# A change to a kernel

A Trainium2 kernel in raw Bass. Each change is traced through the code before it is run; then its result is given, and at the end why.

## The inputs

From the reference program:

~~~python
kernel_name = 'mk_decoder_preln_d4_seqx_r8_496d1c'
~~~

The reference program's inputs, by name, type and shape:

~~~text
x: float32 [16, 128, 128]
ctx_1024: float32 [16, 128, 128]
mask_Bx1x1xS2_bk0: bool [16, 1, 1, 128]
mask_BxSxS2_ff0: float32 [16, 128, 128]
L0_attn_W_qkv: float32 [128, 384]
L0_attn_b_qkv: float32 [384]
L0_attn_W_out: float32 [128, 128]
L0_attn_b_out: float32 [128]
L0_xattn_Wq: float32 [128, 128]
L0_xattn_Wk: float32 [128, 128]
L0_xattn_Wv: float32 [128, 128]
L0_xattn_Wo: float32 [128, 128]
L0_xattn_rel_bias: float32 [16, 32]
L0_ffn_n1_w: float32 [128]
L0_ffn_n2_w: float32 [128]
L0_ffn_wq: float32 [128, 128]
L0_ffn_wk: float32 [128, 128]
L0_ffn_wv: float32 [128, 128]
L0_ffn_wo: float32 [128, 128]
L0_ffn_qn_w: float32 [8]
L0_ffn_kn_w: float32 [8]
L0_ffn_gate_w: float32 [4, 128]
L0_ffn_e0_up: float32 [256, 128]
L0_ffn_e0_down: float32 [128, 256]
L0_ffn_e1_w1: float32 [256, 128]
L0_ffn_e1_w2: float32 [256, 128]
L0_ffn_e1_down: float32 [128, 256]
L0_ffn_e2_l1: float32 [256, 128]
L0_ffn_e2_l2: float32 [256, 256]
L0_ffn_e2_l3: float32 [256, 256]
L0_ffn_e2_l4: float32 [128, 256]
L0_ffn_e3_down: float32 [128, 128]
L0_ffn_e3_up: float32 [256, 128]
L0_ffn_e3_out: float32 [128, 256]
L1_attn_w_qkv: float32 [128, 3072]
L1_attn_w_out: float32 [1024, 128]
L1_attn_b_out: float32 [128]
L1_attn_w_th: float32 [16, 16]
L1_xattn_w_q: float32 [128, 128]
L1_xattn_b_q: float32 [128]
L1_xattn_w_k: float32 [128, 128]
L1_xattn_b_k: float32 [128]
L1_xattn_w_v: float32 [128, 128]
L1_xattn_b_v: float32 [128]
L1_xattn_w_o: float32 [128, 128]
L1_xattn_b_o: float32 [128]
L1_ffn_gate_w: float32 [64, 128]
L1_ffn_gate_bias: float32 [64]
L1_ffn_We_gate: float32 [64, 128, 64]
L1_ffn_We_up: float32 [64, 128, 64]
L1_ffn_We_down: float32 [64, 64, 128]
L1_ffn_Ws_gate: float32 [128, 64]
L1_ffn_Ws_up: float32 [128, 64]
L1_ffn_Ws_down: float32 [64, 128]
L2_attn_Wq: float32 [128, 1024]
L2_attn_Wk: float32 [128, 1024]
L2_attn_Wv: float32 [128, 1024]
L2_attn_Wo: float32 [1024, 128]
L2_attn_bo: float32 [128]
L2_xattn_ln_g: float32 [128]
L2_xattn_ln_b: float32 [128]
L2_xattn_cln_g: float32 [128]
L2_xattn_cln_b: float32 [128]
L2_xattn_Wq: float32 [128, 1024]
L2_xattn_Wkv: float32 [128, 128]
L2_xattn_Wout: float32 [1024, 128]
L2_xattn_W1: float32 [128, 1024]
L2_xattn_W2: float32 [512, 128]
L2_ffn_w_q: float32 [128, 512]
L2_ffn_w_k: float32 [128, 512]
L2_ffn_w_gate: float32 [128, 64]
L2_ffn_value_experts: float32 [8, 8, 128, 64]
L2_ffn_output_experts: float32 [8, 8, 64, 128]
L3_attn_Wq: float32 [128, 128]
L3_attn_bq: float32 [128]
L3_attn_Wk: float32 [128, 128]
L3_attn_bk: float32 [128]
L3_attn_Wv: float32 [128, 128]
L3_attn_bv: float32 [128]
L3_attn_Wo: float32 [128, 128]
L3_attn_bo: float32 [128]
L3_attn_gamma: float32 [128]
L3_attn_beta: float32 [128]
L3_xattn_wq: float32 [128, 128]
L3_xattn_bq: float32 [128]
L3_xattn_wk: float32 [128, 128]
L3_xattn_bk: float32 [128]
L3_xattn_wv: float32 [128, 128]
L3_xattn_bv: float32 [128]
L3_xattn_wo: float32 [128, 128]
L3_xattn_bo: float32 [128]
L3_ffn_gamma: float32 [128]
L3_ffn_beta: float32 [128]
L3_ffn_w_q: float32 [2048, 128]
L3_ffn_keys: float32 [8, 32, 2, 128]
L3_ffn_key_in: float32 [1024, 128]
L3_ffn_key_out: float32 [1024, 128]
~~~

## The kernel

This version passes the check below. Parts that the changes do not touch are left out, as marked.

~~~python
from contextlib import ExitStack
import concourse.bass as bass
from concourse import mybir
# ... lines 4 to 9 stand in the diff
P = 128
NB = 16
PAIRS = NB // 2
LN_EPS = 1e-5
# ... lines 14 to 16 left out
def unit_at(t, s, lag, per_body, units):
# ... lines 18 to 22 left out
def batch_at(t, s, lag, per_body):
    return unit_at(t, s, lag, per_body, 1)
# ... lines 25 to 36 left out
def wait(eng, sem, value):
    if not (isinstance(value, int) and value <= 0):
        eng.wait_ge(sem, value)
class Names:
# ... lines 41 to 43 left out
    def sb(self, name, shape, dt=F32):
        return self.ctx.enter_context(self.nc.sbuf_tensor(f"{self.layer}_{name}", shape, dt))
    def ps(self, name, shape=(P, 512), dt=F32):
        return self.ctx.enter_context(self.nc.psum_tensor(f"{self.layer}_{name}", list(shape), dt))
    def sem(self, name):
        s = self.nc.alloc_semaphore(f"{self.layer}_{name}")
        self.sems.append(s)
        return s
# ... lines 52 to 54 left out
class BankOrder:
    def __init__(self, units, phases):
        self.units, self.phases = units, phases
    def index(self, b, phase, i):
        _, lag, place = self.phases[phase]
        total = i
        for uses, other, at in self.phases:
# ... lines 62 to 66 left out
    def bank(self, b, r, phase, i):
# ... lines 68 to 72 left out
def normed(nc, layer, x, outT, consts, kinds=(("ln", LN_EPS),), z_out=None, gain=None, shift=None):
    GB = 4
    GROUPS = NB // GB
    with ExitStack() as ctx:
# ... lines 77 to 84 left out
        stats_ready = [m.sem(f"stats_ready{i}") for i in range(levels)]
        mv_ready = [m.sem(f"mv_ready{i}") for i in range(levels)]
        spread_ready = [m.sem(f"spread_ready{i}") for i in range(levels)]
        rstd_ready = [m.sem(f"rstd_ready{i}") for i in range(levels)]
        z_ready = [m.sem(f"z_ready{i}") for i in range(levels)]
        turned_full, out_ready = m.sem("turned_full"), m.sem("out_ready")
# ... lines 91 to 93 left out
        def _(dve):
# ... lines 95 to 101 left out
            def scaled(n, k, i):
# ... lines 103 to 105 left out
                for j in range(GB):
                    source = x[:, bass.ds(n * GB + j, 1), :].squeeze(1) if i == 0 else z[0][:, k, j, :]
                    if kinds[i][0] == "ln":
                        nc.vector.tensor_scalar(z[i][:, k, j, :], source, mv[i][:, k, j, 0:1], rstd[i][:, k, j:j + 1],
                                                ALU.subtract, ALU.mult).then_inc(z_ready[i], 1)
# ... lines 111 to 167 left out
        def _(act):
            def body(n0):
                for k in range(2):
                    n = n0 + k
                    act.wait_ge(turned_full, n + 1)
                    to = outT[:, bass.ds(n * GB * P, GB * P)]
                    if gain is not None:
                        nc.scalar.activation(to, turned[k][:, :], ACT.Identity, scale=gain,
                                             bias=shift if shift is not None else 0.0).then_inc(out_ready, 1)
                    else:
                        nc.scalar.copy(to, turned[k][:, :]).then_inc(out_ready, 1)
# ... lines 179 to 182 left out
def attention(nc, layer, qsrc, kvsrc, res, dest, w, consts, heads, dim, lens=None, scale=1.0, causal=False,
              bias=None, keep=None, gone=None, rms=None, kv_shared=False, skip=0, per_seq_mask=None, qscale=1.0, mixed=None,
              tokens_v=None):
    hu = min(heads, 4)
    units = heads // hu
    steps = max(units, 3)
    per = 2 * steps
    RING = min(4, 2 * units)
    kd = 32 if dim == 8 else dim
    groups = heads * kd // P
    kgroups = 1 if kv_shared else groups
    vheads = 1 if kv_shared else heads
    chunks = -(-heads * dim // P)
# ... lines 196 to 201 stand in the diff
        if heads == 1:
            return slice(0, P), 0
        if kd == 32:
# ... lines 205 to 211 stand in the diff
    TAKE, PV = TURN + 1, TURN + 2
    FLIPPED, BACK = PV + units, PV + units + 1
    NORM = BACK + 2 if flip else PV + 1
    DONE = BACK + 3 if flip else PV + units + (2 if units > 2 else 1)
# ... lines 216 to 218 left out
    if rms:
        uses = [("qk", 0, 1), ("spread", 0, 6), ("spread", 1, 7)]
    else:
        uses = [("q", i, 1) for i in range(-(-groups // 4))] + [("k", i, 2) for i in range(-(-kgroups // 4))]
# ... lines 223 to 226 left out
    if flip:
        uses += [("back", 0, BACK)]
    if project_out:
        uses += [("oT", i, DONE) for i in range(-(-chunks // 4))] + [("y", 0, Y)]
    last_k = [use for use in uses if use[0] in ("k", "spread")][-1]
    last_v = [use for use in uses if use[0] == "v"][-1:]
    last_src = sorted((use for use in uses if use[0] in ("q", "k", "v")), key=lambda use: use[2])[-1] if not rms else None
    with ExitStack() as ctx:
        m = Names(nc, ctx, layer)
# ... lines 236 to 243 stand in the diff
        if flip:
            flipped = m.sb("flipped", [P, 2, 4 * P])
            plain = m.sb("plain", [P, 2, units * FW])
        mx = m.sb("mx", [P, RING, hu])
# ... lines 248 to 255 left out
        if bias is not None:
            keeps = m.sb("keeps", [P, 2, P])
            gones = m.sb("gones", [P, 2, P])
            kb = m.sb("kb", [P, 2, heads, P])
        if per_seq_mask is not None:
            smask = m.sb("smask", [P, 2, P])
        if rms:
            qk = m.sb("qk", [P, 2, 2 * P])
# ... lines 264 to 268 left out
        S = [m.ps(f"S{i}") for i in range(2)]
        T = [m.ps(f"T{i}") for i in range(2)]
        O = [m.ps(f"O{i}") for i in range(2)]
        G = [m.ps(f"G{i}") for i in range(2)]
        src_ready = m.sem("src_ready")
        g_full, g_taken = m.sem("g_full"), m.sem("g_taken")
        s_full, added_ready, mx_ready, pr_ready = (m.sem(n) for n in ("s_full", "added_ready", "mx_ready", "pr_ready"))
# ... lines 276 to 283 stand in the diff
            "qk2_ready", "sum_ready", "ms_ready", "rms_ready", "qkn_ready", "wide_ready"))
        order = BankOrder(steps, [(1, lag, place) for place, (_, _, lag) in enumerate(uses)])
        late = max(lag for _, _, lag in uses)
        def g_index(b, use, now, behind=0):
            event = use[2] - now - behind * steps
            assert isinstance(b, int) or DEPTH + event > late - steps
            return order.index(b - behind, uses.index(use), 0)
        def g_bank(b, r, use):
# ... lines 292 to 295 left out
        def _(pool):
            if mixed is None:
# ... lines 298 to 301 left out
                nc.gpsimd.memset(v1[:, :, :, v_at + dim:v_at + dim + 1], 1.0).then_inc(preset, 1)
            if rms:
                nc.gpsimd.memset(wide[:, :, :, :, :], 0.0).then_inc(preset, 1)
            def step(t, s):
                if project_out and (it := batch_at(t, s, ADD, per)):
                    b, r = it.n, it.r
                    pool.wait_ge(g_taken, g_index(b, uses[-1], ADD) + 1)
# ... lines 309 to 311 left out
                if tokens_v is not None and (it := batch_at(t, s, SCORES + 2, per)):
                    b, r = it.n, it.r
                    wait(pool, o_full, (b - 1) * units)
                    nc.gpsimd.tensor_copy(v1[:, r, :, 0:dim], tokens_v[:, bass.ds(b, 1), :].squeeze(1).rearrange(
                        "p (h d) -> p h d", d=dim)).then_inc(v_ready, 1)
                if it := batch_at(t, s, 0, per):
# ... lines 318 to 320 left out
                    elif not isinstance(b, int) or b >= 2:
                        pool.wait_ge(g_full, g_index(b, last_src, 0, behind=2) + 1)
                    tok = bass.ds(b * P, P)
                    if keep is not None:
                        nc.gpsimd.tensor_tensor(skm[:, r, :], kvsrc[:, tok], keep[:, tok], ALU.mult)
                    if not rms:
                        nc.gpsimd.tensor_copy(skv[:, r, :], kvsrc[:, tok])
                    nc.gpsimd.tensor_copy(sq[:, r, :], qsrc[:, tok]).then_inc(src_ready, 1)
                if bias is not None and (it := batch_at(t, s, 2, per)):
                    b, r = it.n, it.r
                    tok = bass.ds(b * P, P)
                    nc.gpsimd.tensor_copy(gones[:, r, :], gone[:, tok])
# ... lines 333 to 344 stand in the diff
                    pool.wait_ge(ms_ready, b + 1)
                    nc.gpsimd.tensor_tensor(ms2[:, r, :], ms2[:, r, :], consts["mhalf"][:, 0:32],
                                            ALU.pow).then_inc(rms_ready, 1)
                if rms and (it := batch_at(t, s, ROOT + 5, per)):
                    b, r = it.n, it.r
                    if isinstance(b, int):
                        wait(pool, s_full, (b - 1) * units)
# ... lines 352 to 363 left out
        def _(pe):
            def scores(u, r):
                wait(pe, added_ready if added else pr_ready, u - 1)
                br, ur = r // units % 2, r % units
                bank = S[r % 2]
                if causal:
                    nc.tensor.matmul(bank[:, 0:hu * P], consts["identb"][:, :], consts["causal"][:, 0:hu * P],
                                     start=True, stop=False)
# ... lines 372 to 378 stand in the diff
                kind, i, lag = use
                if kind in ("q", "k", "qk") or kind == "v" and not rms:
                    pe.wait_ge(src_ready, b + 1)
                elif kind == "v":
                    pe.wait_ge(skv_ready, b + 1)
                elif kind == "spread":
                    pe.wait_ge(wide_ready, b * 2 + i + 1)
                elif kind == "back":
# ... lines 387 to 389 left out
                else:
                    pe.wait_ge(g_taken, g_index(b, uses[-2], Y) + 1)
                wait(pe, g_taken, g_index(b, use, lag) - 1)
                bank = g_bank(b, r, use)
# ... lines 394 to 399 left out
                    last = nc.tensor.matmul(bank[:, 0:2 * P], sq[:, r, :], w["qk"], start=True, stop=True)
# ... lines 401 to 426 left out
            def values(it, b):
                u, r = it.n, it.r
                br, ur = r // units % 2, r % units
                if ur == 0:
                    if tokens_v is None:
                        pe.wait_ge(g_taken, g_index(b, last_v[0], PV) + 1)
# ... lines 433 to 435 left out
                if mixed is not None:
                    bank = O[br][:, 0:P]
# ... lines 438 to 443 left out
                        nc.tensor.matmul(bank, mixed["first"], v1[:, br, heads, :], start=False, stop=False)
                        last = nc.tensor.matmul(bank, consts["ones"][0:1, :], w["bo"], start=False, stop=True)
                elif flip:
                    if ur == 0:
                        wait(pe, flipped_ready, b - 1)
                    for g in range(hu):
                        at = v_at - g * (dim + 1)
                        last = nc.tensor.matmul(O[br][0:FW, ur * P:(ur + 1) * P], v1[:, br, ur * hu + g, at:at + FW],
                                                prT[:, r % RING, g, :], start=(g == 0), stop=(g == hu - 1))
                else:
                    wait(pe, on_ready, u - 1)
                    for g in range(hu):
                        h = 0 if kv_shared else ur * hu + g
                        last = nc.tensor.matmul(O[r % 2][:, g * (dim + 1):(g + 1) * (dim + 1)], prT[:, r % RING, g, :],
                                                v1[:, br, h, :], start=True, stop=True)
# ... lines 459 to 467 stand in the diff
                    values(it, batch_at(t, s, PV, per).n if it.r % units == 0 else None)
                if it := unit_at(t, s, TURN, per, units):
                    u, r = it.n, it.r
                    pe.wait_ge(exp_ready if mixed is None else weight_ready, u + 1)
# ... lines 472 to 476 left out
                for use in uses:
                    if it := batch_at(t, s, use[2], per):
                        fill(it.n, it.r, use)
            skewed(pe, per, DEPTH, step)
        @block.scalar
        def _(act):
            def take(b, r, use):
                kind, i, lag = use
# ... lines 485 to 500 stand in the diff
                    wait(act, qkn_ready, b - 1)
                    last = nc.scalar.copy(qk[:, r, :], bank[:, 0:2 * P])
                elif kind == "v":
                    wait(act, o_full, (b - 1) * units)
                    n = min(512, vcols - 512 * i)
                    last = nc.scalar.copy(v1[:, r, 512 * i // vdim:(512 * i + n) // vdim, v_at:v_at + vdim],
                                          bank[:, 0:n].rearrange("p (h d) -> p h d", d=vdim))
                elif kind == "back":
                    wait(act, on_ready, b - 1)
                    last = nc.scalar.copy(plain[:, r, :].rearrange("p (j c) -> p j c", c=FW),
                                          bank[:, 0:units * P].rearrange("p (j c) -> p j c", c=P)[:, :, 0:FW])
                elif kind == "oT":
                    a, z = 4 * i, min(4 * i + 4, chunks)
                    last = nc.scalar.copy(onT[:, r, a:z, :], bank[:, 0:(z - a) * P].rearrange("p (c j) -> p c j", j=P))
                else:
# ... lines 516 to 521 stand in the diff
                        take(it.n, it.r, use)
                if it := unit_at(t, s, EXP, per, units):
                    u, r = it.n, it.r
                    act.wait_ge(pr_ready, u + 1)
                    nc.scalar.activation(pr[:, r % RING, :, :], pr[:, r % RING, :, :], ACT.Exp,
                                         scale=scale).then_inc(exp_ready, 1)
                if it := unit_at(t, s, TAKE, per, units):
# ... lines 529 to 531 left out
                    nc.scalar.copy(prT[:, r % RING, :, :], T[r % 2][:, 0:hu * P].rearrange("p (h j) -> p h j", h=hu)
                                   ).then_inc(prT_ready, 1)
                if flip and (it := batch_at(t, s, FLIPPED, per)):
                    b, r = it.n, it.r
                    act.wait_ge(o_full, (b + 1) * units)
                    act.wait_ge(cleared, 1)
                    nc.scalar.copy(flipped[0:FW, r, :], O[r][0:FW, 0:4 * P]).then_inc(flipped_ready, 1)
# ... lines 539 to 545 stand in the diff
                    row = bass.ds(b, 1)
                    nc.vector.tensor_tensor(dest[:, row, :].squeeze(1), res[:, row, :].squeeze(1), O[r][:, 0:P],
                                            ALU.add).then_inc(out_ready, 1)
                if it := unit_at(t, s, SOFT, per, units):
                    u, r = it.n, it.r
                    br, ur = r // units % 2, r % units
                    dve.wait_ge(s_full, u + 1)
                    wait(dve, t_full, u - RING + 1)
                    sc = S[r % 2][:, 0:hu * P].rearrange("p (h j) -> p h j", j=P)
                    if added:
# ... lines 556 to 561 stand in the diff
                                dve.wait_ge(mask_landed[br], masks_until(t, s))
                            term = smask[:, br, :].unsqueeze(1).to_broadcast([P, hu, P])
                        nc.vector.tensor_tensor(pr[:, r % RING, :, :], sc, term, ALU.add).then_inc(added_ready, 1)
                        dve.wait_ge(added_ready, u + 1)
# ... lines 566 to 568 left out
                    nc.vector.tensor_tensor(pr[:, r % RING, :, :], sc,
                                            mx[:, r % RING, :].unsqueeze(2).to_broadcast([P, hu, P]),
                                            ALU.subtract).then_inc(pr_ready, 1)
# ... lines 572 to 578 left out
                    nc.vector.tensor_scalar(rz[:, r % 2, :], rz[:, r % 2, :], mixed["rows"], None,
                                            ALU.mult).then_inc(added_up, 1)
# ... lines 581 to 584 left out
                if flip and (it := batch_at(t, s, NORM, per)):
                    b, r = it.n, it.r
                    dve.wait_ge(g_taken, g_index(b, uses[-3], NORM) + 1)
                    o = plain[:, r, :].rearrange("p (h d) -> p h d", d=dim + 1)
                    nc.vector.reciprocal(rz[:, r, :], o[:, :, dim]).then_inc(rz_ready, 1)
# ... lines 590 to 594 left out
                if mixed is None and not flip and (it := unit_at(t, s, NORM, per, units)):
                    u, r = it.n, it.r
                    br, ur = r // units % 2, r % units
                    dve.wait_ge(o_full, u + 1)
                    o = O[r % 2][:, 0:hu * (dim + 1)].rearrange("p (h d) -> p h d", d=dim + 1)
                    nc.vector.reciprocal(rz[:, r % 2, :], o[:, :, dim]).then_inc(rz_ready, 1)
# ... lines 601 to 603 left out
                    to = on[:, br, mine] if project_out else tokens_v[
                        :, bass.ds(batch_at(t, s - ur, NORM, per).n, 1), mine].squeeze(1)
                    dve.wait_ge(rz_ready, u + 1)
                    nc.vector.tensor_tensor(to.rearrange("p (h d) -> p h d", d=dim), o[:, :, 0:dim],
                        rz[:, r % 2, :].unsqueeze(2).to_broadcast([P, hu, dim]), ALU.mult).then_inc(on_ready, 1)
                if rms and (it := batch_at(t, s, ROOT, per)):
                    b, r = it.n, it.r
                    dve.wait_ge(g_taken, g_index(b, uses[0], ROOT) + 1)
                    nc.vector.tensor_tensor(qk2[:, r, :], qk[:, r, :], qk[:, r, :], ALU.mult).then_inc(qk2_ready, 1)
# ... lines 613 to 618 left out
                if rms and (it := batch_at(t, s, SPREAD, per)):
# ... lines 620 to 627 left out
                    wait(dve, s_full, (b - 1) * units)
# ... lines 629 to 640 left out
def relative_bias(nc, layer, bias, scratch, rel_biasT, buckets, mirror):
    heads = bias.shape[1]
    with ExitStack() as ctx:
# ... lines 644 to 648 left out
        near_full, near_ready, stored, read_back, turned_full = (m.sem(n) for n in (
# ... lines 650 to 660 left out
        def _(act):
            act.wait_ge(near_full, 1)
            nc.scalar.copy(by_distance[:, :], near[0:heads, 0:2 * P]).then_inc(near_ready, 1)
# ... lines 664 to 668 left out
        def _(sp):
# ... lines 670 to 672 left out
            rows = scratch[:, 0:P].unsqueeze(0)
            rows = bass.AP(tensor=scratch.tensor, offset=scratch.offset, ap=[[1, P], [2 * P, heads], [1, P]])
            sp.dma_start(skewed_rows[:, :, :], rows).then_inc(read_back, 16)
        block_ctx.close()
        m.clear()
def key_mask(nc, layer, raw, keep, gone, mask):
    with ExitStack() as ctx:
        m = Names(nc, ctx, layer)
        landed = m.sem("landed")
        block_ctx = ExitStack()
        block = block_ctx.enter_context(nc.Block())
        @block.sync
        def _(sp):
            sp.dma_start(raw[:, :], mask.partition_broadcast(P)).then_inc(landed, 16)
        @block.vector
        def _(dve):
            dve.wait_ge(landed, 16)
            nc.vector.tensor_copy(keep[:, :], raw[:, :])
            nc.vector.tensor_scalar(gone[:, :], raw[:, :], 1e9, -1e9, ALU.mult, ALU.add)
        block_ctx.close()
        m.clear()
def fold_heads(nc, layer, folded, w):
# ... lines 695 to 697 left out
    with ExitStack() as ctx:
# ... lines 699 to 701 left out
        mixed_ready, used, full = m.sem("mixed_ready"), m.sem("used"), m.sem("full")
# ... lines 703 to 730 left out
def token_logits(pe, nc, banks, aT, wT, experts, full):
    each = 512 // experts
    for b in range(NB):
        bank, at = divmod(b, each)
        last = nc.tensor.matmul(banks[bank][:, at * experts:(at + 1) * experts], aT[:, b * P:(b + 1) * P], wT,
                                start=True, stop=True)
    last.then_inc(full, 1)
def chain(dve, sem):
    count = [0]
    def link(ins):
        count[0] += 1
        ins.then_inc(sem, 1)
        dve.wait_ge(sem, count[0])
    return link
def grouped_gate(nc, layer, aT, wT, gate_bias, lower, combine):
    E, GR = 64, 8
    EG = E // GR
    with ExitStack() as ctx:
# ... lines 749 to 757 left out
        full, scores_ready, step_done, gone_ready = (m.sem(n) for n in ("full", "scores_ready", "step_done", "gone"))
# ... lines 759 to 815 left out
def top2_gate(nc, layer, aT, wT, lower, combine):
    E = 4
    with ExitStack() as ctx:
# ... lines 819 to 823 left out
        bank = m.ps("logits")
        full, ready, exp_ready, step_done = m.sem("full"), m.sem("ready"), m.sem("exp_ready"), m.sem("step_done")
# ... lines 826 to 835 left out
        def _(dve):
# ... lines 837 to 844 left out
            v.tensor_tensor(p[:, :, :], p[:, :, :], per_token(top), ALU.subtract).then_inc(ready, 1)
# ... lines 846 to 865 left out
def head_gates(nc, layer, aT, wT, order, combine):
    C, E = 64, 8
    with ExitStack() as ctx:
# ... lines 869 to 873 left out
        full, ready, step_done = m.sem("full"), m.sem("ready"), m.sem("step_done")
# ... lines 875 to 900 left out
def four_experts(nc, layer, aT, z1, x, w, consts, combine, skip):
# ... lines 902 to 927 left out
    with ExitStack() as ctx:
# ... lines 929 to 933 left out
        O = [m.ps(f"O{i}") for i in range(2)]
        h_full, act_took, dve_took, o_full, weighed_ready, summed_ready, base_ready, added = (m.sem(n) for n in (
# ... lines 936 to 1004 left out
        def _(pool):
            nc.gpsimd.tensor_tensor(x[:, :, :], x[:, :, :], z1[:, :, :], ALU.add).then_inc(base_ready, 1)
            pool.wait_ge(base_ready, 1)
            def body(n):
                for s in range(SUB):
                    b = n * SUB + s
                    pool.wait_ge(summed_ready, b + 1)
                    to = x[:, bass.ds(b, 1), skip:P].squeeze(1)
                    nc.gpsimd.tensor_tensor(to, to, summed[:, s % 2, :], ALU.add).then_inc(added, 1)
# ... lines 1014 to 1016 left out
def gated_ffn(nc, layer, aT, res, dest, w, consts, widths, combine=None, dim_f=64, given=None):
    units = len(widths)
    steps = max(units, 2)
    per = 2 * steps
# ... lines 1021 to 1031 left out
    with ExitStack() as ctx:
# ... lines 1033 to 1041 left out
        src_ready, pair_full, gate_ready, gated_ready, h_ready, t_full, hT_ready, down_done, out_ready = (
            m.sem(n) for n in ("src_ready", "pair_full", "gate_ready", "gated_ready", "h_ready", "t_full",
# ... lines 1044 to 1055 left out
        def _(pe):
            def step(t, s):
                if given is None and (it := unit_at(t, s, UP, per, units)):
                    u, r = it.n, it.r
                    br, ur = divmod(r, units)
# ... lines 1061 to 1067 left out
                if it := unit_at(t, s, DOWN, per, units):
                    u, r = it.n, it.r
                    br, ur = divmod(r, units)
# ... lines 1071 to 1074 left out
                    for c in range(chunks):
                        rows = min(P, widths[ur] - c * P)
# ... lines 1077 to 1095 left out
        def _(act):
            def step(t, s):
                if it := unit_at(t, s, TAKE, per, units):
# ... lines 1099 to 1102 left out
                    rows, chunks = min(P, n), -(-n // P)
# ... lines 1104 to 1113 left out
        def _(dve):
            def step(t, s):
# ... lines 1116 to 1121 left out
                if it := unit_at(t, s, GATED, per, units):
                    u, r = it.n, it.r
                    br, ur = divmod(r, units)
# ... lines 1125 to 1148 left out
def expert_values(nc, layer, aT, values, w, combine, heads):
# ... lines 1150 to 1152 left out
    per, ring = 2 * heads, 4
    OUT = 3
    with ExitStack() as ctx:
# ... lines 1156 to 1159 left out
        src_ready, full, weighed_ready = (m.sem(n) for n in ("src_ready", "full", "weighed_ready"))
# ... lines 1161 to 1171 left out
        def _(pe):
            def step(t, s):
                if it := unit_at(t, s, 1, per, heads):
                    u, r = it.n, it.r
                    br, h = divmod(r, heads)
# ... lines 1177 to 1205 left out
def linear_attention(nc, layer, aT, z, x, w, consts, eps=1e-6):
    HEADS, DIM = 16, 8
    steps = 4
    per = 2 * steps
    QKV, LOW, ELU, LENGTH, KNORM, KV, OWN = range(1, 8)
    ATT, ATT_T, PROJ, NORM, ROOT, OUT = range(8, 14)
    with ExitStack() as ctx:
        m = Names(nc, ctx, layer)
        src = m.sb("src", [P, 2, P])
        low = m.sb("low", [P, 2, 2 * P])
        qk = m.sb("qk", [P, 2, 2 * P])
# ... lines 1217 to 1230 left out
        (src_ready, qkv_full, low_ready, exp_ready, qk_ready, v_ready, k2_ready, length_ready, root_ready, kn_ready,
         kv_full, kv_ready, att_full, att_ready, y_full, y_ready, stats_ready, mv_ready, rstd_ready, n1_ready,
         n2_ready, n3_ready, eps_ready) = (m.sem(n) for n in names)
# ... lines 1234 to 1288 left out
        def _(act):
            def step(t, s):
                if it := batch_at(t, s, ATT_T, per):
# ... lines 1292 to 1294 left out
                    nc.scalar.copy(attT[:, r, :], Ap[r][:, 0:P]).then_inc(att_ready, 1)
                if it := batch_at(t, s, LOW, per):
                    b, r = it.n, it.r
                    act.wait_ge(low_ready, b + 1)
                    nc.scalar.activation(low[:, r, :], low[:, r, :], ACT.Exp).then_inc(exp_ready, 1)
                if it := batch_at(t, s, LENGTH, per):
# ... lines 1301 to 1303 left out
                    nc.scalar.copy(v[:, r, :], Q[r][:, 2 * P:3 * P]).then_inc(v_ready, 1)
            skewed(act, per, OUT, step)
        @block.vector
        def _(dve):
            def step(t, s):
                if it := batch_at(t, s, LOW, per):
                    b, r = it.n, it.r
                    dve.wait_ge(qkv_full, b + 1)
                    nc.vector.tensor_scalar(low[:, r, :], Q[r][:, 0:2 * P], 0.0, None, ALU.min).then_inc(low_ready, 1)
                if it := batch_at(t, s, OUT, per):
                    b, r = it.n, it.r
                    dve.wait_ge(rstd_ready, b + 1)
                    nc.vector.tensor_scalar(n1[:, r, :], y[:, r, :], mv[:, r, 0:1], spread[:, r:r + 1],
                                            ALU.subtract, ALU.mult).then_inc(n1_ready, 1)
# ... lines 1318 to 1322 left out
                    to = x[:, bass.ds(b, 1), :].squeeze(1)
# ... lines 1324 to 1368 left out
def batch_norm(nc, layer, aT, outT, gamma, beta, consts, eps):
    PART = 512
    parts = NB * P // PART
    with ExitStack() as ctx:
# ... lines 1373 to 1375 left out
        step_done, spread_ready, rstd_ready, gain_ready = (m.sem(n) for n in (
# ... lines 1377 to 1398 left out
def fold_keys(nc, layer, folded, wq, keysT, count, nk):
    with ExitStack() as ctx:
        m = Names(nc, ctx, layer)
        bank = m.ps("bank")
        full = m.sem("full")
# ... lines 1404 to 1417 left out
def expert_retrieval(nc, layer, zT, xnT, x, w, consts, room=None, heads=8, nk=32):
# ... lines 1419 to 1422 left out
    per = 2
    HALF = heads // 2
    SIM, RANK, TURN, HID, PROJ, OUT = 1, 2, 3, 4, 5, 6
    with ExitStack() as ctx:
# ... lines 1427 to 1455 left out
        (src_ready, sim_full, o_full, sims_ready, gelu_ready, chain_done, gless_ready, exp_ready, scaled_ready,
         outer_ready, weight_ready, wT_full, hw_ready, y_full, added, preset, inside_ready, shared_ready) = (m.sem(n) for n in names)
# ... lines 1458 to 1516 left out
        def _(act):
            def step(t, s):
# ... lines 1519 to 1523 left out
                if it := batch_at(t, s, SIM, per):
# ... lines 1525 to 1527 left out
                    nc.scalar.copy(sims[:, r, :, :], Sp[:, :].rearrange("p (g k) -> p g k", k=nk)).then_inc(sims_ready, 1)
# ... lines 1529 to 1536 left out
        def _(dve):
            v = nc.vector
            def step(t, s):
                if it := batch_at(t, s, OUT, per):
                    b, r = it.n, it.r
                    dve.wait_ge(y_full, b + 1)
                    to = x[:, bass.ds(b, 1), :].squeeze(1)
                    v.tensor_tensor(to, to, Yp[r][:, 0:P], ALU.add).then_inc(added, 1)
# ... lines 1545 to 1553 left out
                if it := batch_at(t, s, RANK, per):
# ... lines 1555 to 1578 left out
                    v.tensor_tensor(gless[:, :, :], gbest[:, :, :], gbest[:, :, 0:1].to_broadcast([P, heads, K]),
                                    ALU.subtract).then_inc(gless_ready, 1)
# ... lines 1581 to 1622 left out
def load(nc, pairs, layer="load"):
    ctx = ExitStack()
    m = Names(nc, ctx, layer)
    landed = m.sem("landed")
    with nc.Block() as block:
        @block.sync
        def _(sp):
            for to, src in pairs:
                sp.dma_start(to, src).then_inc(landed, 16)
# ... lines 1632 to 1656 left out
def decoder(nc, io, out):
    with ExitStack() as ctx:
        def sb(name, shape, dt=F32):
            return ctx.enter_context(nc.sbuf_tensor(name, shape, dt))
        x = sb("x", [P, NB, P])
# ... lines 1662 to 1667 stand in the diff
        landed = [nc.alloc_semaphore(f"weights{i}_landed") for i in range(2)]
        basics_landed = nc.alloc_semaphore("basics_landed")
        def fetch(stage):
            nc.sync.dma_start(halves[stage % 2][:, 0:columns(stage)], io[f"w_{STAGES[stage][0]}"]
                              ).then_inc(landed[stage % 2], 16)
        def begin(stage):
            with nc.Block() as block:
                @block.sync
                def _(sp):
                    if stage == 0:
                        basics = [(x[:, :, :], io["x"])] + [(t[:, :], io[n]) for n, t in consts.items()]
                        for to, src in basics:
                            sp.dma_start(to, src).then_inc(basics_landed, 16)
                        fetch(0)
                        sp.dma_start(ctxT[:, :], io["ctxT"]).then_inc(basics_landed, 16)
# ... lines 1683 to 1693 left out
        attention(nc, "L0a", zT, zT, x, x, w, consts, heads=1, dim=P, scale=float(P) ** -0.5)
        w = begin(1)
        with ExitStack() as own:
            def part(name, shape, dt=F32):
# ... lines 1698 to 1705 stand in the diff
            attention(nc, "L0x", zT, ctxT, x, x, w, consts, heads=16, dim=8, bias=bias[:, :, :], keep=keep, gone=gone)
        w = begin(2)
        with ExitStack() as own:
            z = own.enter_context(nc.sbuf_tensor("z_block", [P, NB, P], F32))
            combine = own.enter_context(nc.sbuf_tensor("combine4", [P, NB, 4], F32))
            eps = 1.1920929e-07
            normed(nc, "L0f_norm", x, zT, consts, kinds=[("ln", LN_EPS), ("rms", eps)], z_out=z, gain=w["n1"])
            attention(nc, "L0f", zT, zT, z, z, w, consts, heads=16, dim=8, scale=8.0 ** -0.5, causal=True,
                      rms=dict(eps=eps), skip=32)
# ... lines 1715 to 1738 left out
        with ExitStack() as own:
            cT = own.enter_context(nc.sbuf_tensor("cT", [P, NB * P], F32))
            with nc.sbuf_tensor("ctx_tokens", [P, NB, P], F32) as tokens:
# ... lines 1742 to 1781 left out
def kernel(**inputs):
# ... lines 1783 to 1788 left out
    def by_token(t):
        return t.transpose(1, 0, 2)
    def chunks(t):
# ... lines 1792 to 1798 stand in the diff
        u = v.shape[1]
        return v.reshape(t.shape[0], u // 2, 2, 4, 64).transpose(0, 1, 3, 2, 4).reshape(t.shape[0], -1)
    def every_row(t):
        return np.broadcast_to(t.reshape(1, -1), (P, t.size))
    def one_hot_buckets():
        distance = np.arange(2 * P) - (P - 1)
        far = np.abs(distance)
        large = 8 + (np.log(np.maximum(far, 1).astype(np.float32) / 8) / math.log(P / 8) * 8).astype(np.int32)
# ... lines 1807 to 1811 left out
    def cross(p, names, turn):
        q, k, v, o, bq, bk, bv, bo = (a[p + n] for n in names)
# ... lines 1814 to 1819 left out
    bq, bk, bv = np.split(a["L0_attn_b_qkv"], 3)
# ... lines 1821 to 1826 left out
    w["L0_ffn"] = {"qk": np.concatenate([f["wq"].T, f["wk"].T], 1), "v": f["wv"].T, "o": f["wo"].T,
                   "qkn": every_row(np.concatenate([np.tile(f["qn_w"], 16), np.tile(f["kn_w"], 16)])),
# ... lines 1829 to 1858 left out
    w["L3_attn"] = {"q": f["Wq"], "kv": np.concatenate([f["Wk"], f["Wv"]], 1), "o": f["Wo"], "bq": every_row(f["bq"]),
                    "bkv": np.concatenate([f["bk"], f["bv"]]), "bo": f["bo"], "gamma": every_row(f["gamma"]),
                    "beta": every_row(f["beta"]), "blocks": (i[:, None] // 8 == i[None, :] // 8).astype(np.float32)}
    w["L3_xattn"] = cross("L3_xattn_", ("wq", "wk", "wv", "wo", "bq", "bk", "bv", "bo"), False)
    w["L3_ffn"] = {"gamma": a["L3_ffn_gamma"][:, None], "beta": a["L3_ffn_beta"][:, None],
                   "wq": chunks(a["L3_ffn_w_q"]), "keysT": a["L3_ffn_keys"].transpose(3, 2, 0, 1).reshape(P, -1),
                   "key_inT": a["L3_ffn_key_in"].T, "key_out": chunks(a["L3_ffn_key_out"]),
                   "iota": every_row(np.arange(32, dtype=np.float32)),
                   "order": every_row(8 - np.arange(8, dtype=np.float32))}
# ... lines 1868 to 1874 stand in the diff
        "ident": np.eye(P, dtype=np.float32), "ones": np.ones((P, P), np.float32),
        "mhalf": np.full((P, 32), -0.5, np.float32), "identb": np.eye(P, dtype=bf16),
        "causal": np.tile(np.where(i[None, :] > i[:, None], -1e30, 0.0).astype(bf16), (1, 4)),
        "window": np.tile(np.where(seen, 0.0, -1e30).astype(bf16), (1, 4)),
    }
    for stage, (name, parts) in enumerate(STAGES):
        packed, at = np.zeros((P, columns(stage)), np.float32), 0
        for part, width in parts:
# ... lines 1883 to 1889 left out
    io = {n: nc.dram_tensor(f"in_{n}", t.shape, mybir.dt.from_np(t.dtype), kind="ExternalInput").ap()
# ... lines 1891 to 1895 left out
~~~

## The check

Each version is built for the chip and then run in the instruction-level simulator with its race detector on. The run must end, and the outputs must be finite and agree with the reference within bounds. A version can fail by a data race, a semaphore race, a deadlock, NaN or inf, wrong values, a read of memory that it has not written, or a refusal by the build. The simulator fills memory that was never written with NaN and refuses most reads of bytes that still belong to an earlier tile.

## Change 1, to the kernel above

~~~diff
--- before.py
+++ after.py
@@ -4,6 +4,7 @@
 ALU = mybir.AluOpType
 ACT = mybir.ActivationFunctionType
 F32 = mybir.dt.float32
+F32R = mybir.dt.float32r
 BF16 = mybir.dt.bfloat16
 I32 = mybir.dt.int32
 AX = mybir.AxisListType
@@ -196,6 +197,8 @@
     vcols = vheads * dim if mixed is None else (heads + 1) * P
     vdim = dim if mixed is None else P
     project_out = mixed is None and tokens_v is None
+    stacked = dim == 8 and not rms
+    BY_DVE = 6
     flip = dim == 8
     FW = 4 * (dim + 1)
     def place(u, g):
@@ -205,7 +208,7 @@
             return slice(32 * u, 32 * u + 32), g
         return slice(64 * (u % 2), 64 * (u % 2) + 64), (u // 2) * 4 + g
     ROOT, SPREAD = 3, 5
-    SCORES = 9 if rms else 4
+    SCORES = 9 if rms else 5 if stacked else 4
     SOFT = SCORES + 1
     EXP, WEIGH = SOFT + 1, SOFT + 2
     TURN = EXP + (1 if mixed is None else 2)
@@ -236,8 +239,10 @@
         sq = m.sb("sq", [P, 2, P])
         skv = m.sb("skv", [P, 2, P])
         skm = m.sb("skm", [P, 2, P]) if keep is not None else skv
-        qT = m.sb("qT", [P, 2, groups, P])
-        kT = m.sb("kT", [P, 2, kgroups, P])
+        qT = m.sb("qT", [P, 2, groups, P], F32R if stacked else F32)
+        kT = m.sb("kT", [P, 2, kgroups, P], F32R if stacked else F32)
+        raw = {kind: m.sb("raw_" + kind, [P, groups, P]) for kind in "qk"} if stacked else {}
+        high = m.sb("high", [P, groups, P]) if stacked else None
         v1 = m.sb("v1", [P, 2, heads + 1, P] if mixed is not None else
                   [P, 2, heads, FW + 3 * (dim + 1)] if flip else [P, 2, vheads, dim + 1])
         v_at = 3 * (dim + 1) if flip else 0
@@ -276,8 +281,10 @@
         exp_ready, t_full, prT_ready = m.sem("exp_ready"), m.sem("t_full"), m.sem("prT_ready")
         o_full, rz_ready, on_ready = m.sem("o_full"), m.sem("rz_ready"), m.sem("on_ready")
         out_ready, preset = m.sem("out_ready"), m.sem("preset")
+        own_step = m.sem("own_step")
         kb_step, kb_ready, mask_landed = m.sem("kb_step"), m.sem("kb_ready"), [m.sem("mask0"), m.sem("mask1")]
         v_ready = m.sem("v_ready")
+        parts_ready, half_ready, signed = m.sem("parts_ready"), m.sem("half_ready"), m.sem("signed")
         flipped_ready, skv_ready, cleared = m.sem("flipped_ready"), m.sem("skv_ready"), m.sem("cleared")
         weight_ready, added_up = m.sem("weight_ready"), m.sem("added_up")
         qk2_ready, sum_ready, ms_ready, rms_ready, qkn_ready, wide_ready = (m.sem(n) for n in (
@@ -333,12 +340,13 @@
                     nc.gpsimd.tensor_copy(keeps[:, r, :], keep[:, tok]).then_inc(kb_step, 1)
                     wait(pool, kb_step, b * 2 + 1)
                     wait(pool, added_ready, (b - 1) * units)
-                    nc.gpsimd.tensor_tensor(kb[:, r, :, :], bias,
-                                            keeps[:, r, :].unsqueeze(1).to_broadcast([P, heads, P]),
+                    some = [P, heads - BY_DVE, P]
+                    nc.gpsimd.tensor_tensor(kb[:, r, BY_DVE:, :], bias[:, BY_DVE:, :],
+                                            keeps[:, r, :].unsqueeze(1).to_broadcast(some),
                                             ALU.mult).then_inc(kb_step, 1)
                     pool.wait_ge(kb_step, b * 2 + 2)
-                    nc.gpsimd.tensor_tensor(kb[:, r, :, :], kb[:, r, :, :],
-                                            gones[:, r, :].unsqueeze(1).to_broadcast([P, heads, P]),
+                    nc.gpsimd.tensor_tensor(kb[:, r, BY_DVE:, :], kb[:, r, BY_DVE:, :],
+                                            gones[:, r, :].unsqueeze(1).to_broadcast(some),
                                             ALU.add).then_inc(kb_ready, 1)
                 if rms and (it := batch_at(t, s, ROOT + 1, per)):
                     b, r = it.n, it.r
@@ -372,7 +380,8 @@
                 for g in range(hu):
                     rows, c = place(ur, g)
                     kc = 0 if kv_shared else c
-                    last = nc.tensor.matmul(bank[:, g * P:(g + 1) * P], qT[rows, br, c, :], kT[rows, br, kc, :],
+                    a, z = qT[rows, br, c, :], kT[rows, br, kc, :]
+                    last = nc.tensor.matmul(bank[:, g * P:(g + 1) * P], a, z,
                                             start=not causal, stop=(g == hu - 1) or not causal)
                 last.then_inc(s_full, 1)
             def fill(b, r, use):
@@ -459,9 +468,13 @@
                 last.then_inc(o_full, 1)
             if mixed is None:
                 pe.wait_ge(preset, 2 if rms else 1)
+            if stacked:
+                pe.wait_ge(signed, 1)
             def step(t, s):
                 if it := unit_at(t, s, SCORES, per, units):
-                    if it.r % units == 0:
+                    if it.r % units == 0 and stacked:
+                        pe.wait_ge(parts_ready, batch_at(t, s, SCORES, per).n * 2 + 2)
+                    elif it.r % units == 0:
                         pe.wait_ge(g_taken, g_index(batch_at(t, s, SCORES, per).n, last_k, SCORES) + 1)
                     scores(it.n, it.r)
                 if it := unit_at(t, s, PV, per, units):
@@ -485,16 +498,20 @@
                 act.wait_ge(g_full, g_index(b, use, lag + 1) + 1)
                 bank = g_bank(b, r, use)
                 if kind in ("q", "k", "spread"):
-                    wait(act, s_full, (b - 1) * units)
+                    if stacked:
+                        wait(act, parts_ready, 2 * b - 1 if kind == "q" else 2 * b)
+                    else:
+                        wait(act, s_full, (b - 1) * units)
                     to, total = (kT, kgroups) if (kind, i) in (("k", i), ("spread", 1)) else (qT, groups)
                     first = 0 if kind == "spread" else 4 * i
                     past = min(first + 4, total)
+                    to = raw[kind][:, first:past, :] if stacked else to[:, r, first:past, :]
                     if "b" + kind in w:
                         for c in range(first, past):
-                            last = nc.scalar.activation(to[:, r, c, :], bank[:, (c % 4) * P:(c % 4 + 1) * P],
+                            last = nc.scalar.activation(to[:, c - first, :], bank[:, (c % 4) * P:(c % 4 + 1) * P],
                                                         ACT.Identity, bias=w["b" + kind][:, c:c + 1])
                     else:
-                        last = nc.scalar.activation(to[:, r, first:past, :],
+                        last = nc.scalar.activation(to,
                                                     bank[:, 0:(past - first) * P].rearrange("p (c j) -> p c j", j=P),
                                                     ACT.Copy, scale=qscale if kind == "q" else 1.0)
                 elif kind == "qk":
@@ -516,6 +533,8 @@
                     wait(act, out_ready, b - 1)
                     last = nc.scalar.copy(ysb[:, r, :], bank[:, 0:P])
                 last.then_inc(g_taken, 1)
+            if stacked:
+                act.wait_ge(signed, 1)
             def step(t, s):
                 for use in uses:
                     if it := batch_at(t, s, use[2] + 1, per):
@@ -539,7 +558,40 @@
             skewed(act, per, DEPTH, step)
         @block.vector
         def _(dve):
+            if stacked:
+                if "bk" in w:
+                    nc.vector.tensor_tensor(w["bk"], w["bk"], consts["signs"][:, 34:35].to_broadcast([P, groups]),
+                                            ALU.mult)
+                nc.vector.tensor_tensor(w["k"].rearrange("p (q c) -> p q c", c=32),
+                                        w["k"].rearrange("p (q c) -> p q c", c=32),
+                                        consts["signs"][:, 0:32].unsqueeze(1).to_broadcast([P, 4 * groups, 32]),
+                                        ALU.mult).then_inc(signed, 1)
+            def parts(b, r, kind, use, lag):
+                to, low = (qT, 32) if kind == "q" else (kT, 33)
+                dve.wait_ge(g_taken, g_index(b, use, lag) + 1)
+                wait(dve, s_full, (b - 1) * units)
+                wait(dve, parts_ready, 2 * b + (0 if kind == "q" else 1))
+                nc.vector.tensor_scalar(high[:, :, :].bitcast(I32), raw[kind][:, :, :].bitcast(I32), -4096, None,
+                                        ALU.bitwise_and).then_inc(half_ready, 1)
+                dve.wait_ge(half_ready, 2 * b + (1 if kind == "q" else 2))
+                nc.vector.scalar_tensor_tensor(to[:, r, :, :], raw[kind][:, :, :], consts["signs"][:, low:low + 1],
+                                               high[:, :, :], ALU.mult, ALU.subtract).then_inc(parts_ready, 1)
             def step(t, s):
+                if stacked:
+                    for kind, use in (("q", uses[0]), ("k", uses[1])):
+                        if it := batch_at(t, s, use[2] + 2, per):
+                            parts(it.n, it.r, kind, use, use[2] + 2)
+                if bias is not None and (it := batch_at(t, s, 3, per)):
+                    b, r = it.n, it.r
+                    dve.wait_ge(kb_step, b * 2 + 1)
+                    some = [P, BY_DVE, P]
+                    nc.vector.tensor_tensor(kb[:, r, 0:BY_DVE, :], bias[:, 0:BY_DVE, :],
+                                            keeps[:, r, :].unsqueeze(1).to_broadcast(some),
+                                            ALU.mult).then_inc(own_step, 1)
+                    dve.wait_ge(own_step, b * 2 + 1)
+                    nc.vector.tensor_tensor(kb[:, r, 0:BY_DVE, :], kb[:, r, 0:BY_DVE, :],
+                                            gones[:, r, :].unsqueeze(1).to_broadcast(some),
+                                            ALU.add).then_inc(own_step, 1)
                 if mixed is not None and (it := batch_at(t, s, ADD, per)):
                     b, r = it.n, it.r
                     dve.wait_ge(o_full, (b + 1) * units)
@@ -556,6 +608,7 @@
                         if bias is not None:
                             if ur == 0:
                                 dve.wait_ge(kb_ready, batch_at(t, s, SOFT, per).n + 1)
+                                dve.wait_ge(own_step, batch_at(t, s, SOFT, per).n * 2 + 2)
                             term = kb[:, br, ur * hu:(ur + 1) * hu, :]
                         else:
                             if ur == 0:
@@ -1662,6 +1715,7 @@
         zT = sb("zT", [P, NB * P])
         ctxT = sb("ctxT", [P, NB * P])
         consts = {"ident": sb("ident", [P, P]), "ones": sb("ones", [P, P]), "mhalf": sb("mhalf", [P, 32]),
+                  "signs": sb("signs", [P, 35]),
                   "identb": sb("identb", [P, P], BF16), "causal": sb("causal", [P, 4 * P], BF16),
                   "window": sb("window", [P, 4 * P], BF16)}
         halves = [sb(f"weights{i}", [P, max(columns(s) for s in range(i, len(STAGES), 2))]) for i in range(2)]
@@ -1698,8 +1752,8 @@
                 return own.enter_context(nc.sbuf_tensor(name, shape, dt))
             bias = part("bias", [P, 16, P])
             keep, gone = part("keep", [P, NB * P]), part("gone", [P, NB * P])
-            raw = part("raw_mask", [P, NB * P], I32)
-            key_mask(nc, "L0x_mask", raw, keep, gone, io["mask"])
+            with nc.sbuf_tensor("raw_mask", [P, NB * P], I32) as raw:
+                key_mask(nc, "L0x_mask", raw, keep, gone, io["mask"])
             relative_bias(nc, "L0x_bias", bias, nc.dram_tensor("by_distance", [16, 2 * P], F32, kind="Internal").ap(),
                           w["rel"][0:32, :], w["buckets"][0:32, :], w["mirror"])
             normed(nc, "L0x_norm", x, zT, consts)
@@ -1792,7 +1846,8 @@
         return t.reshape(-1, P, t.shape[1]).transpose(1, 0, 2).reshape(P, -1)
     def spread(t):
         o = np.zeros((t.shape[0], 4, 4, 32), t.dtype)
-        o[:, :, :, 0:8] = t.reshape(-1, 4, 4, 8).transpose(0, 2, 1, 3)
+        for copy in range(4):
+            o[:, :, :, 8 * copy:8 * copy + 8] = t.reshape(-1, 4, 4, 8).transpose(0, 2, 1, 3)
         return o.reshape(-1, 4 * P)
     def halves(t):
         v = t.reshape(t.shape[0], -1, 4, 64)
@@ -1868,7 +1923,12 @@
     block = (i - 1) // 16
     seen = (i[None, :] <= i[:, None]) & ((i[None, :] == 0) | (block[None, :] >= block[:, None] - 2))
     bf16 = ml_dtypes.bfloat16
+    copy = np.arange(P) % 32 // 8
+    sign = np.where((copy == 0) | (copy == 3), 1.0, -1.0).astype(np.float32)
+    signs = np.concatenate([every_row(sign[0:32]), (copy >= 2)[:, None], (copy % 2)[:, None], sign[:, None]],
+                           1).astype(np.float32)
     arrays = {
+        "signs": signs,
         "x": by_token(a["x"]), "ctx": by_token(a["ctx_1024"]), "ctxT": a["ctx_1024"].reshape(NB * P, P).T,
         "mask": a["mask_Bx1x1xS2_bk0"].reshape(1, NB * P).astype(np.int32),
         "mask_add": by_token(a["mask_BxSxS2_ff0"]).reshape(P, NB * P),
~~~

### Trace

1. The hunks in order:
- `F32R` is defined.
- `stacked` and `BY_DVE = 6` are added.
- `SCORES` goes from 4 to 5 when stacked.
- `qT`/`kT` become F32R. New buffers are `raw_q`, `raw_k` and `high`, each `[P, 4, P]`.
- Semaphores `own_step`, `parts_ready`, `half_ready` and `signed` are added.
- Pool's `kb` work is cut to heads 6..15.
- The scores operands are renamed, and PE waits on `signed` and `parts_ready`.
- ACT's take writes `raw` and waits on `parts_ready` and `signed`.
- DVE gains the sign prologue, `parts`, and the `kb` work for heads 0..5. SOFT gains an `own_step` wait.
- The constant `signs` `[P, 35]` is added, and `raw_mask` is scoped.
- `spread` makes four copies, and the host builds `signs`.

2. Shapes for L0x: heads 16, dim 8, kd 32, so groups 4, hu 4, units 4, steps 4, per 8. `uses[0]` is q at lag 1 and `uses[1]` is k at lag 2, one entry each because `-(-4 // 4)` is 1. `w["k"]` has 512 columns. With c=32 that gives q=16 = `4 * groups`, which matches the broadcast.

3. Algebra. Is the score still q·k? The four 8-row copies sit in each 32-row tile. For q, column 32 is `copy >= 2`, so copies 0,1 hold -qh and copies 2,3 hold q-qh = ql. For k, the weight and bias first get sign (+,-,-,+), and column 33 is `copy % 2`.
- Copy 0: (-qh)(-kh) = qh·kh.
- Copy 1: (-qh)(-kl) = qh·kl.
- Copy 2: ql·(+kh), since raw is -k and the result is -(-kh).
- Copy 3: ql·kl.

The sum is (qh+ql)(kh+kl). Sign truncation by the mask is symmetric, because it clears 12 mantissa bits of a sign-magnitude word. The values close.

4. Host data. `signs` is 32+1+1+1 = 35 columns, as allocated. `sign[0:32]` repeats with period 32, matching `(q c)`. The bias uses column 34, a per-partition sign. `consts.items()` loads `io["signs"]`. The total waited for on `basics_landed` is in left-out lines.

5. Operand legality. The AND acts on int32 views. The Trainium skill's page on DVE scalar operands says that raw-bit mode passes raw bits and that an immediate is a raw 32-bit pattern, so -4096 means 0xFFFFF000. `scalar_tensor_tensor` takes two SBUF tensors starting at partition 0 and an fp32 [P,1] scalar. It writes F32R into the very buffers PE reads as F32R, and both matmul operands share that dtype. How the builder encodes the immediate is not printed.

6. Prologue. DVE scales `bk`, then `w["k"]`, and increments `signed` once. PE and ACT both wait for 1 before their steps. The `bk` product carries no increment, but it precedes on the in-order DVE queue and the later instruction's completion is the signal. The two instructions touch different bytes.

7. `parts` counts. `parts_ready` runs q0→1, k0→2, q1→3, k1→4.
- ACT's q take for b waits 2b-1: b=1 waits 1, meaning q0's read of `raw_q` is over; b=15 waits 29.
- The k take waits 2b: b=1 waits 2.
- `high` is single. q waits 2b and k waits 2b+1 before overwriting it.
- `half_ready` waits 1, 2, 3, 4 in turn, so each AND result is complete before use.
- Slot r of `qT`/`kT` is rewritten after `s_full >= (b-1)*4`, the last score of b-2.
- PE waits `n*2+2`, both parts of its batch.

These counts close.

8. Deadlock by the new lags. q: fill 4b+1, take 4b+2, part 4b+3. k: fill 4b+2, take 4b+3, part 4b+4. Scores begin at 4b+5. Each of these stages waits for the one before it, at an earlier step. PV=10 and TAKE=9. The v take waits `o_full >= (b-1)*4`, whose last unit has its ACT TAKE at step 4(b-2)+3+9 = 4b+4. ACT handles `take` before TAKE inside a step, so a v lag of 3 would close a cycle at 4b+4. Would that happen? The v lag lies in left-out lines 223 to 226, shared with the rms case. That case has SCORES 9 and would need a lag of at least 8 by the same sum (TAKE 13 gives 4b+8). The printed `SCORES + 2` for tokens_v suggests a lag tied to SCORES. No cycle follows from printed lines.

9. `kb` split. Pool increments `kb_step` at keeps (2b+1) and multiply (2b+2). DVE waits 2b+1. The gones copy precedes the keeps copy on Pool, and each Q7 core does its shares in order, so the later completion covers it. DVE's `own_step` is 2b+1 then 2b+2, and SOFT waits both `kb_ready` and 2b+2 at ur=0. Unit 1 (heads 4..7) straddles the split at 6, and both parts are ready by then. DVE's rewrite of slot r at step 4b+3 follows the batch b-2 read by unit 3 at 4(b-2)+6+3 = 4b+1, whose completion DVE itself waited for.

10. Does Pool overwrite `keeps`/`gones` slot r while DVE still reads it? The copies at step 4b+2 stand before this batch's `added_ready` wait. Batch b-1's wait was for 4(b-2), whose last increment is DVE's SOFT at step 4b-3, after the own work for b-2 at 4b-5. For b=3 that is `added_ready >= 4` from step 9, after step 7. For b=15 it is 52. Those batches close.

11. The case b=2 differs: batch 1's value is 0 and `wait` skips it. The remaining printed wait is `g_full` for `last_src` of batch 0 at Pool step 8. If that fill is at PE step 5 or later, it stands behind scores 0, which waited `parts_ready >= 2`. DVE produced that at step 4, after its batch 0 `own` work at step 3, so the chain closes. If v fills at step 3 or 4, nothing printed orders batch 0's DVE read against Pool's write at step 10. This turns on the same unseen v lag, so it is a possible race and not shown.

12. Memory. `raw_mask` frees 8 KiB after `key_mask` has closed its block. The three new buffers take 2 KiB each. `key_mask` is its only visible reader. The four new semaphores belong to `m`.

13. `g_index` at `parts` has event -2. The existing Pool call reaches two batches back with a lower event for a source lag below 6, and `late` moves with SCORES. The G residues of BACK 15 and DONE 18 mod 4 match those of the rms layer, 19 and 22.

14. Weighing. No printed line gives a certain failure. The riskiest access is Pool's overwrite of `gones`/`keeps` under DVE's new reads. It is closed from b=3 by `wait(pool, added_ready, (b - 1) * units)`. At b=2 it is closed only if the v fill follows the scores' `parts_ready` wait. An early v lag would give the race of step 11 or the cycle of step 8. The forecast is a pass with that reserve.

Verdict before the run: it passes the check (chance of passing: 64 in 100).

### Result

The version passed the check.

## Why change 1 passed

A near version failed with a data race:

~~~text
RaceCondition: Single-core race (core 0)
WRITE(L1x_high) without proper synchronization with prior op READ(L1x_high) which is DVE instruction #1452, but this WRITE is only synchronized with DVE instructions through #1451.
[cut]
~~~

From that version to this one:

~~~diff
--- before.py
+++ after.py
@@ -571,4 +571,5 @@
                 dve.wait_ge(g_taken, g_index(b, use, lag) + 1)
                 wait(dve, s_full, (b - 1) * units)
+                wait(dve, parts_ready, 2 * b + (0 if kind == "q" else 1))
                 nc.vector.tensor_scalar(high[:, :, :].bitcast(I32), raw[kind][:, :, :].bitcast(I32), -4096, None,
                                         ALU.bitwise_and).then_inc(half_ready, 1)
~~~

`high` is one buffer shared by the q and k parts of every batch. `scalar_tensor_tensor` reads it, and the next part's `bitwise_and` overwrites it.

The line that holds it is `wait(dve, parts_ready, 2 * b + (0 if kind == "q" else 1))`. At b=0 the k part waits for 1, the end of the q part's read. At b=1 the q part waits for 2, the end of k0's read.

At the k part of batch 0 in L1x, the other waits do not cover this. `half_ready` shows only that the `bitwise_and` finished. `s_full` reaches scores of batch b-2. Through `g_taken`, ACT's own `parts_ready` waits prove 2b-1 before a q part and 2b before a k part, one short each time.

The near version lacks only this line. Its message names a write of `L1x_high` after a read by DVE #1452, synchronised only through #1451. Likely #1451 is the `bitwise_and` that `half_ready` covers and #1452 the `scalar_tensor_tensor`. The message does not give the batch.

The rule comes from the message: a later DVE write must be synchronized with the earlier DVE read of the same bytes, here by a wait that covers it. The Trainium skill measures a same-engine read-after-write as unsafe; it does not measure this write-after-read, and no chip run is shown.

The trace in hindsight. The forecast was right. Step 7 decided it: "`high` is single. q waits 2b and k waits 2b+1 before overwriting it." That is the wait the near version lacks, and the counts recompute. 

Step 14 ranked the `gones`/`keeps` overwrite as riskiest instead; that pair was not the one that broke in the near version.

Steps 8 and 11 rested on the left-out v lag, and step 8's link to `SCORES + 2` was a guess. The pass settles, for the simulator, that no cycle and no reported race arises there. Step 4 left the `basics_landed` total open, and the pass settles it; step 5 left the encoding of -4096 open, and there the pass shows only that the build took the immediate and that the outputs agree within bounds. The passing version shows no second fault.

To carry over. When a single scratch buffer is reused by successive instruction pairs on DVE, check that a wait or an explicit drain before the next write covers the last reader, not merely the previous writer or one count less.
